# A change to a kernel

A Trainium2 kernel in raw Bass. Each change is traced through the code before it is run; then its result is given, and at the end why.

## The inputs

From the reference program:

~~~python
kernel_name = 'mk_conv_preact_d2_conv_nchw384_r4_25cd39'
_drawn_inputs = setup_inputs
def setup_inputs(seed: int=0):
    np.random.seed(seed)
    _w = jnp.asarray
    def _rec_inputs():
        import jax
        import jax.numpy as jnp
        _gk = jax.random.key(seed)
        x = -0.0002221 + 1 * jax.random.normal(jax.random.fold_in(_gk, 1), (16, 96, 16, 16), jnp.float32)
        return x
    x = _rec_inputs()
    def _L0_conv_setup():
        import jax, jax.numpy as jnp
        import numpy as np
        from jax import lax
        NUM_HEADS = 8
        EPS = 1e-12
        def _l2norm(t):
            n = jnp.sqrt(jnp.sum(t * t, axis=-1, keepdims=True))
            return t / jnp.maximum(n, EPS)
        key = jax.random.key(seed)
        k1, k2, k3, k4 = jax.random.split(key, 4)
        b, c, h, w = (16, 96, 16, 16)
        x = jax.random.normal(k1, (b, c, h, w), dtype=jnp.float32)
        w_qkv = jax.random.normal(k2, (3 * c, c), dtype=jnp.float32) * (1.0 / np.sqrt(c))
        w_dw = jax.random.normal(k3, (3 * c, 1, 3, 3), dtype=jnp.float32) * (1.0 / 3.0)
        w_proj = jax.random.normal(k4, (c, c), dtype=jnp.float32) * (1.0 / np.sqrt(c))
        temperature = jnp.ones((1, NUM_HEADS, 1, 1), dtype=jnp.float32)
        return {'x': x, 'w_qkv': w_qkv, 'w_dw': w_dw, 'w_proj': w_proj, 'temperature': temperature}
    _L0_conv_all = _L0_conv_setup()
    _L0_conv_in = {k: v for k, v in _L0_conv_all.items() if k in ('w_qkv', 'w_dw', 'w_proj', 'temperature')}
    del _L0_conv_all
    def _L1_conv_setup():
        import jax, jax.numpy as jnp
        import numpy as np
        B, C, H, W = (32, 96, 28, 28)
        E, HID, K = (4, 96, 2)
        key = jax.random.key(seed)
        ks = jax.random.split(key, 5)
        x = jax.random.normal(ks[0], (B, C, H, W), jnp.float32)
        gate_w = jax.random.normal(ks[1], (C, E), jnp.float32) * 0.02
        gate_b = jnp.zeros((E,), jnp.float32)
        w1 = jax.random.normal(ks[2], (E, HID, C), jnp.float32) * 0.02
        b1 = jnp.zeros((E, HID), jnp.float32)
        w2 = jax.random.normal(ks[3], (E, C, HID), jnp.float32) * 0.02
        b2 = jnp.zeros((E, C), jnp.float32)
        return {'x': x, 'gate_w': gate_w, 'gate_b': gate_b, 'w1': w1, 'b1': b1, 'w2': w2, 'b2': b2}
    _L1_conv_all = _L1_conv_setup()
    _L1_conv_in = {k: v for k, v in _L1_conv_all.items() if k in ('gate_w', 'gate_b', 'w1', 'b1', 'w2', 'b2')}
    del _L1_conv_all
    return {'x': x, 'L0_conv_w_qkv': _L0_conv_in['w_qkv'], 'L0_conv_w_dw': _L0_conv_in['w_dw'], 'L0_conv_w_proj': _L0_conv_in['w_proj'], 'L0_conv_temperature': _L0_conv_in['temperature'], 'L1_conv_gate_w': _L1_conv_in['gate_w'], 'L1_conv_gate_b': _L1_conv_in['gate_b'], 'L1_conv_w1': _L1_conv_in['w1'], 'L1_conv_b1': _L1_conv_in['b1'], 'L1_conv_w2': _L1_conv_in['w2'], 'L1_conv_b2': _L1_conv_in['b2']}
def setup_inputs(seed=0):
    import zlib
    import numpy as np
    out = dict(_drawn_inputs(seed))
    spreads = {'L0_conv_temperature': (1.0, 0.6),
     'L1_conv_gate_b': (0.0, 0.8),
     'L1_conv_b1': (0.0, 0.335),
     'L1_conv_b2': (0.0, 0.1)}
    factors = {'L1_conv_gate_w': 8.0}
    for name, (base, spread) in spreads.items():
        noise = np.random.default_rng([zlib.crc32(name.encode()), seed]).standard_normal(out[name].shape)
        drawn = base * np.exp(spread * noise) if base else spread * noise
        out[name] = jnp.asarray(drawn.astype(out[name].dtype))
    for name, factor in factors.items():
        out[name] = (out[name] * factor).astype(out[name].dtype)
    return out
~~~

## The kernel

This version passes the check below. Parts that the changes do not touch are left out, as marked.

~~~python
from contextlib import ExitStack
import concourse.bass as bass
from concourse import mybir
ALU = mybir.AluOpType
ACT = mybir.ActivationFunctionType
AX = mybir.AxisListType
F32 = mybir.dt.float32
F16 = mybir.dt.float16
BF16 = mybir.dt.bfloat16
B, C, H, W = 16, 96, 16, 16
HW = H * W
PAIRS = B // 2
T = 2 * HW
TILES = T // 128
TAPS = 9
HEADS = 8
D = C // HEADS
GROUP = C // 32
EXPERTS = 4
ED = EXPERTS * C
MT = ED // 128
QK = 2 * C
GN_EPS = 1e-5
L2_EPS = 1e-12
X_SCALE = 16.0
W_SCALE = 16.0
TINY = 1e-20
TOP_DIFF = 14
URANK = 6
U = 2 * URANK
VP = W + 1
VROWS = 2 * H + 1
PACKS = 6
CONSTS = [("ident", 128), ("avg", C), ("dev", C), ("head", C), ("slot", D), ("tri", 16),
          ("sel", 2), ("part", 3)]
CONST_AT = {}
# ... lines 37 to 40 left out
CONST_W = _at
def build(nc, x, w_qkv, w_dw, w_proj, temperature, gate_w, gate_b, w1, b1, w2, b2, consts, out):
    ctx = ExitStack()
    with ctx:
        def sb(name, shape, dt=F32):
            return ctx.enter_context(nc.sbuf_tensor(name, shape, dt))
        def sem(name):
            return ctx.enter_context(nc.semaphore(name))
        cst = sb("cst", [128, CONST_W])
        def const(name, parts):
            a, b = CONST_AT[name]
            return cst[0:parts, a:b]
        wqkv_sb = sb("wqkv_sb", [C, 3, C])
        wdw_sb = sb("wdw_sb", [C, 3, TAPS])
# ... lines 55 to 74 left out
        wc = sb("wc", [C, TAPS, QK])
        w_a = sb("w_a", [128, TAPS, QK], F16)
        w_b = sb("w_b", [128, TAPS, QK], F16)
        w_c = sb("w_c", [C, 3, QK], F16)
        wv_hi = sb("wv_hi", [C, C], F16)
# ... lines 80 to 99 left out
        x_a = [sb(f"x_a{p}", [128, *grid], F16) for p in range(2)]
        x_b = [sb(f"x_b{p}", [128, *grid], F16) for p in range(2)]
        x_c = [sb(f"x_c{p}", [C, *grid[1:]], F16) for p in range(2)]
        x_lo = [sb(f"x_lo{p}", [C, *grid], F16) for p in range(2)]
# ... lines 104 to 129 left out
        NT = PAIRS * TILES
# ... lines 131 to 168 left out
        bank = [ctx.enter_context(nc.psum_tensor(f"bank{n}", [128, 512], F32)) for n in range(8)]
        qk_ps = bank[0:2]
        v_ps = bank[2]
# ... lines 172 to 176 left out
        MEAN, DEVI, VAR, MIX, LOGIT = 0, 4, 8, 16, 16 + QK
        SQ, RK = QK, QK + 4
        in_w = sem("in_w")
        in_dw = sem("in_dw")
        in_late = sem("in_late")
        in_x = [sem(f"in_x{i}") for i in range(2)]
        in_rest = sem("in_rest")
        ones_set = sem("ones_set")
        pads_set = sem("pads_set")
# ... lines 186 to 188 left out
        wc_full = sem("wc_full")
        wc_hi_set = sem("wc_hi_set")
        wc_lo_set = sem("wc_lo_set")
        wv_set = sem("wv_set")
# ... lines 193 to 210 left out
        lo_mid = sem("lo_mid")
        lo_ready = sem("lo_ready")
        packed = [sem(f"packed{p}") for p in range(2)]
        w_packed = sem("w_packed")
# ... lines 215 to 263 left out
        def wait(eng, s, value):
            if not isinstance(value, int) or value > 0:
                eng.wait_ge(s, value)
        def wait_apart(eng, s, value):
            wait(eng, s, value)
            if not isinstance(value, int):
                eng.sem_inc(passed, 1)
        def pair_packed(pair, parity):
            return 8 * PACKS * (pair - parity) + 16 * PACKS
        def inner(t, dx):
            return t[0:C, dx, :, 1:H + 1, :]
        def window(t, half, dy):
            r = 8 * half + dy
            return t[:, r:r + 8, :].rearrange("c h w -> c (h w)")
        def turns(eng, turn):
            def short(i):
                turn(i, i % 2, i + 1 < PAIRS, 0 <= i < PAIRS, 0 <= i - 1 < PAIRS, 0 <= i - 2 < PAIRS,
                     0 <= i - 3 < PAIRS - 1)
            for i in range(-1, 3):
                short(i)
            with eng.Fori(1, 3) as k:
                turn(2 * k + 1, 1, True, True, True, True, True)
                turn(2 * k + 2, 0, True, True, True, True, True)
            for i in range(7, PAIRS + 2):
                short(i)
        def v_window(dy, dx):
            at = (1 + dy) * VP + 1 + dx
            return v_grid[:, at:at + VROWS * VP].rearrange("c (r w) -> c r w", w=VP)[:, :, 0:W]
        block = ctx.enter_context(nc.Block())
        @block.sync
        def _(eng):
            def load(i, landed):
                eng.dma_start(x_sb[:, i, :].rearrange("c (b t) -> c b t", b=2), x_dram[i]).then_inc(landed, 16)
            def pack(i, par):
                wait_apart(eng, hi_ready, i + 1)
                wait_apart(eng, tile_done, 4 * (i - 1))
                eng.dma_start(x_b[par][0:C], x_a[par][0:C]).then_inc(packed[par], 16)
                wait_apart(eng, lo_ready, i + 1)
                eng.dma_start(x_a[par][C:128], x_lo[par][0:32]).then_inc(packed[par], 16)
                eng.dma_start(x_b[par][C:128], x_lo[par][32:64]).then_inc(packed[par], 16)
                for dx in range(3):
                    eng.dma_start(x_c[par][32 * dx:32 * dx + 32], x_lo[par][64:C, dx]).then_inc(packed[par], 16)
            load(0, in_x[0])
            eng.dma_start(wdw_all[:, :], w_dw[0:QK].rearrange("o a b c -> (o a b c)").unsqueeze(0)
                          .broadcast_to([C, QK * TAPS])).then_inc(in_dw, 16)
            load(1, in_x[1])
            pack(0, 0)
            eng.wait_ge(wc_hi_set, 3)
            eng.dma_start(w_a[C:128, :, :], w_a[0:32, :, :]).then_inc(w_packed, 16)
            eng.dma_start(w_b[C:128, :, :], w_a[32:64, :, :]).then_inc(w_packed, 16)
            for dx in range(3):
                eng.dma_start(w_c[32 * dx:32 * dx + 32, :, :],
                              w_a[64:C, :, :].rearrange("c (y x) o -> c y x o", y=3)[:, :, dx, :]).then_inc(w_packed, 16)
            for dst, src in ((wproj_sb[:, :], w_proj), (gate_w_sb[:, :], gate_w),
                             (w1_sb[:, :, :], w1.rearrange("e d c -> (e d) c")
                              .rearrange("(m p) c -> p m c", p=128)),
                             (w2_sb[:, :].rearrange("p (e d) -> p e d", e=EXPERTS), w2.rearrange("e o d -> o e d")),
                             (b2_sb[:, :], b2),
                             (gate_b_sb[:, :], gate_b.unsqueeze(0).broadcast_to([128, EXPERTS])),
                             (temp_all[:, :], temperature.rearrange("a h b c -> a (h b c)").broadcast_to([C, HEADS]))):
                eng.dma_start(dst, src).then_inc(in_late, 16)
            eng.dma_start(b1_sb[:, :], b1.rearrange("e d -> (e d)").rearrange("(m p) -> p m", p=128),
                          allow_slow_non_contiguous=True).then_inc(in_late, 16)
            for i in range(2, PAIRS):
                load(i, in_rest)
            pack(1, 1)
            with eng.Fori(1, PAIRS // 2) as k:
                for p in range(2):
                    pack(2 * k + p, p)
            with eng.Fori(0, PAIRS // 2) as k:
                for p in range(2):
                    i = 2 * k + p
                    eng.wait_ge(y_taken, i + 1)
                    eng.dma_start(out_dram[i], out_sb[p][:, :].rearrange("c (b t) -> c b t", b=2))\
                       .then_inc(stored[p], 16)
            for p in range(2):
                eng.wait_ge(stored[p], 16 * PAIRS // 2)
        @block.scalar
        def _(eng):
            eng.dma_start(cst[:, :], consts).then_inc(in_c, 16)
            eng.dma_start(wqkv_sb[:, :, :], w_qkv.rearrange("(s o) c -> o s c", s=3)).then_inc(in_w, 16)
            eng.dma_start(wdw_sb[:, :, :], w_dw.rearrange("(s o) a b c -> o s (a b c)", s=3)).then_inc(in_w, 16)
            eng.sem_inc(hid_free, 3)
            def copy_late():
                eng.wait_ge(late_T, 1)
                eng.copy(wprojT[:, :], out_ps[0:C, 0:C])
                eng.copy(w1_hi[:, :, :], hid_ps[1][0:C, 0:ED].rearrange("p (m d) -> p m d", m=MT))
                eng.copy(w2T[:, :, :], hid_ps[2][:, 0:MT * C].rearrange("p (m d) -> p m d", m=MT))\
                   .then_inc(late_set, 1)
            def take_v(i):
                eng.wait_ge(v_ready, i + 1)
                wait(eng, tap_done, 8 * i)
                if isinstance(i, int) and i == 0:
                    eng.wait_ge(pads_set, 1)
                grid = v_grid[:, VP:VP + 2 * (H + 1) * VP].rearrange(
                    "c (b h w) -> c b h w", b=2, w=VP)[:, :, 0:H, 1:W + 1]
                eng.copy(grid, v_ps[0:C, :].rearrange("c (b h w) -> c b h w", b=2, w=W)).then_inc(v_taken, 1)
            def centre_tap(i, par):
                eng.wait_ge(v_taken, i + 1)
                wait(eng, out_done, i - 1)
                if isinstance(i, int) and i == 0:
                    eng.wait_ge(prep, 6)
                eng.activation(v_acc[par][:, :, :], v_window(0, 0), ACT.Copy, scale=v_taps[:, 4:5])\
                   .then_inc(v_init, 1)
            def take_qk(i, b):
                eng.wait_ge(tile_done, TILES * i + 2 * b + 2)
                wait(eng, gram_done, i)
                src = qk_ps[b][:, 0:2 * QK].rearrange("p (t o) -> p t o", t=2)
                eng.copy(qk_sb[:, 2 * b:2 * b + 2, :], src)
                eng.activation(qk_sq[:, 2 * b:2 * b + 2, :], src, ACT.Square).then_inc(qk_taken, 1)
            def relu(m, lo, hi):
                for n in range(lo, hi):
                    eng.wait_ge(hid_done, MT * m + n + 1)
                    eng.activation(hidden[:, m, n, :], hid_ps[n][:, :], ACT.Relu,
                                   bias=b1_sb[:, n:n + 1], scale=w1_back[:, n:n + 1]).then_inc(hid_free, 1)
            def turn(i, par, nxt, conv, att, moe, hid):
# ... lines 380 to 385 left out
                if nxt:
                    eng.wait_ge(norm_done, i + 2)
                    wait(eng, lo_mid, i)
                    for b in range(2):
                        a = eng.activation(xs[q][:, b * HW:(b + 1) * HW], x_sb[:, i + 1, b * HW:(b + 1) * HW],
# ... lines 391 to 395 left out
                        eng.wait_ge(pads_set, i + 2)
                    src = xs[q][:, :].rearrange("c (b h w) -> c b h w", b=2, w=W)
                    eng.copy(inner(x_a[q], 1), src).then_inc(hi_mid, 1)
                    eng.copy(inner(x_a[q], 0)[:, :, :, 1:W], src[:, :, :, 0:W - 1])
                    eng.copy(inner(x_a[q], 2)[:, :, :, 0:W - 1], src[:, :, :, 1:W]).then_inc(hi_ready, 1)
                if att:
                    eng.wait_ge(sc_ready, i)
                    eng.activation(sc_exp[:, :, :], sc_in[:, :, :], ACT.Exp).then_inc(exp_ready, 1)
                if nxt:
                    eng.wait_ge(lo_mid, i + 2)
                    src = inner(x_lo[q], 1)
                    eng.copy(inner(x_lo[q], 0)[:, :, :, 1:W], src[:, :, :, 0:W - 1])
                    eng.copy(inner(x_lo[q], 2)[:, :, :, 0:W - 1], src[:, :, :, 1:W]).then_inc(lo_ready, 1)
                if conv:
                    take_qk(i, 0)
                def xn2_half(b):
                    return eng.activation(xn2[par][:, b * HW:(b + 1) * HW], x_sb[:, i - 2, b * HW:(b + 1) * HW],
                                          ACT.Identity, scale=rstd[:, 2 + b:3 + b], bias=shift[:, 2 + b:3 + b])
# ... lines 414 to 422 left out
                if moe:
                    xn2_half(1).then_inc(xn2_ready, 1)
                    eng.wait_ge(xn2_ready, i - 1)
                    eng.copy(xn2_hi[par][:, :], xn2[par][:, :]).then_inc(xn2_hi_ready, 1)
                if isinstance(i, int) and i == -1:
                    for g in range(3):
                        eng.wait_ge(wc_full, g + 1)
                        eng.copy(w_a[0:C, 3 * g:3 * g + 3, :], wc[:, 3 * g:3 * g + 3, :]).then_inc(wc_hi_set, 1)
                        if g == 0:
                            eng.copy(wv_hi[:, :], v_ps[0:C, 0:C]).then_inc(wv_set, 1)
                if conv:
                    take_qk(i, 1)
                if isinstance(i, int) and i == 0:
# ... lines 436 to 449 left out
        def _(eng):
            eng.memset(mv[:, :, :], 1.0)
            eng.memset(minus_half[:, :], -0.5).then_inc(ones_set, 1)
            eng.memset(x_sb[:, PAIRS, :], 0.0).then_inc(ones_set, 1)
            for p in range(2):
                for t in (x_a[p], x_lo[p]):
                    for row in (0, H + 1):
                        eng.memset(t[0:C, :, :, row, :], 0.0)
                    eng.memset(inner(t, 0)[:, :, :, 0:1], 0.0)
                    z = eng.memset(inner(t, 2)[:, :, :, W - 1:W], 0.0)
                if p == 0:
                    z = eng.memset(v_grid[:, :], 0.0)
                z.then_inc(pads_set, 1)
            eng.memset(ones[:, :], 1.0).then_inc(ones_set, 1)
            def low_parts(i, q):
                wait_apart(eng, hi_mid, i + 2)
                wait_apart(eng, tile_done, 4 * i)
                eng.tensor_tensor(inner(x_lo[q], 1), xs[q][:, :].rearrange("c (b h w) -> c b h w", b=2, w=W),
                                  inner(x_a[q], 1), ALU.subtract).then_inc(lo_mid, 1)
            def turn(i, par, nxt, conv, att, moe, hid):
                q = 1 - par
                if att:
                    sq = qk_sq[:, :, :].rearrange("p (b h) o -> p b h o", b=2)
                    wait_apart(eng, qk_taken, 2 * i)
                    eng.tensor_tensor(sq_sum[:, :, :], sq[:, :, 0, :], sq[:, :, 1, :], ALU.add).then_inc(sq_ready, 1)
                eng.wait_ge(eps_ready, i + 2)
                eng.tensor_tensor(rstd[:, :], var_eps[:, :], minus_half[:, :], ALU.pow).then_inc(rstd_ready, 1)
                if att:
                    eng.wait_ge(norm2_ready, i)
                    eng.tensor_tensor(rnorm[:, :], norm2[:, :], minus_half[:, :], ALU.pow).then_inc(rnorm_ready, 1)
                if nxt:
                    low_parts(i, q)
                if moe:
                    wait_apart(eng, xn2_hi_ready, i - 1)
                    eng.tensor_tensor(xn2_lo[par][:, :], xn2[par][:, :], xn2_hi[par][:, :], ALU.subtract)\
                       .then_inc(xn2_lo_ready, 1)
            turns(eng, turn)
        @block.tensor
        def _(eng):
            def prepare_qkv():
                eng.wait_ge(prep, 5)
                for s in range(3):
                    to = sc_ps[0:C, s * C:(s + 1) * C] if s < 2 else v_ps[0:C, 0:C]
                    mm = eng.transpose(to, wqkv_scaled[:, s, :], const("ident", C)[:, 0:C])
                mm.then_inc(wT_ready, 1)
            def prepare_late():
                eng.wait_ge(w1_step, 4)
                eng.transpose(out_ps[0:C, 0:C], wproj_sb[:, :], const("ident", C)[:, 0:C])
                for m in range(MT):
                    eng.transpose(hid_ps[1][0:C, m * 128:(m + 1) * 128], w1_scaled[:, m, :], const("ident", 128))
                    mm = eng.transpose(hid_ps[2][:, m * C:(m + 1) * C], w2_sb[:, m * 128:(m + 1) * 128],
                                       const("ident", C)[:, 0:C])
                mm.then_inc(late_T, 1)
            def conv_taps(i, par, n, first, last):
                b, half = n // 2, n % 2
                if half == 0 and first == 0:
                    wait(eng, qk_taken, 2 * i + b - 1)
                ps = qk_ps[b][:, half * QK:(half + 1) * QK]
                for t in range(first, last):
                    dy, dx = t // 3, t % 3
                    if t == 0 and n == 0:
                        if isinstance(i, int) and i == 0:
                            eng.wait_ge(w_packed, 16 * 5)
                            eng.wait_ge(wc_lo_set, 3)
                        eng.wait_ge(packed[par], pair_packed(i, par))
                    eng.matmul(ps, window(x_a[par][:, dx, b], half, dy), w_a[:, t, :], start=(t == 0), stop=False,
                               skip_group_check=True)
                    mm = eng.matmul(ps, window(x_b[par][:, dx, b], half, dy), w_b[:, t, :], start=False,
                                    stop=False, skip_group_check=True)
                    if dx == 2:
                        mm = eng.matmul(ps, window(x_c[par][:, b], half, dy), w_c[:, dy, :], start=False,
                                        stop=(t == TAPS - 1), skip_group_check=True)
                if last == TAPS:
                    mm.then_inc(tile_done, 1)
            def norm_means(i):
                eng.wait_ge(mv_ready, i + 2)
                wait(eng, norm_done, i + 1)
                wait(eng, logit_free, i - 1)
                if isinstance(i, int) and i == -1:
                    eng.wait_ge(in_c, 16)
                eng.matmul(small_ps[0:C, MEAN:MEAN + 4], const("avg", C), mv[:, :, 0], start=True, stop=True)
                eng.matmul(small_ps[0:C, DEVI:DEVI + 4], const("dev", C), mv[:, :, 0], start=True, stop=True)\
                   .then_inc(mean_ready, 1)
            def norm_vars(i):
                eng.wait_ge(vd_ready, i + 2)
                eng.matmul(small_ps[0:C, VAR:VAR + 4], const("avg", C), var_dev[:, :], start=True, stop=True)\
                   .then_inc(var_ready, 1)
            def project_v(i, par):
                eng.wait_ge(hi_ready, i + 1)
                eng.wait_ge(lo_mid, i + 1)
                wait(eng, v_taken, i)
                wait(eng, hid_free, MT * (i - 4) + 4)
                if isinstance(i, int) and i == 0:
                    eng.wait_ge(wv_set, 2)
                for n, (wt, xt) in enumerate(((wv_hi, x_a), (wv_lo, x_a), (wv_hi, x_lo))):
                    mm = eng.matmul(v_ps[0:C, :], wt[:, :], inner(xt[par], 1), start=(n == 0), stop=(n == 2))
                mm.then_inc(v_ready, 1)
            def gram(i):
                eng.wait_ge(qk_taken, 2 * i)
                wait(eng, rk_taken, i - 1)
                for b in range(2):
                    for h in range(2):
                        eng.matmul(sc_ps[0:C, b * C:(b + 1) * C], qk_sb[:, 2 * b + h, 0:C],
                                   qk_sb[:, 2 * b + h, C:QK], start=(h == 0), stop=(h == 1))
            def norms(i):
                eng.wait_ge(sq_ready, i)
                if isinstance(i, int) and i == 1:
                    eng.wait_ge(ones_set, 3)
                for b in range(2):
                    for kind in range(2):
                        at = SQ + 2 * kind + b
                        mm = eng.matmul(sc_ps[0:C, at:at + 1], sq_sum[:, b, kind * C:(kind + 1) * C],
                                        ones[:, 0:1], start=True, stop=True)
                mm.then_inc(gram_done, 1)
            def spread_rk(i):
                eng.wait_ge(diag_ready, i)
                eng.matmul(sc_ps[0:C, RK:RK + 2 * D], const("head", C), k_diag[:, :, :].rearrange("p b e -> p (b e)"),
                           start=True, stop=True).then_inc(rk_done, 1)
            def mix_heads(i):
                eng.wait_ge(attn_ready, i)
                eng.wait_ge(norm_done, i + 2)
                if isinstance(i, int) and i == 1:
                    eng.wait_ge(late_set, 1)
                for b in range(2):
                    mm = eng.matmul(small_ps[0:C, MIX + b * C:MIX + (b + 1) * C], attn[:, b, :], wprojT[:, :],
                                    start=True, stop=True)
                mm.then_inc(mix_done, 1)
            def apply_mix(i, par):
                eng.wait_ge(mix_ready, i)
                eng.wait_ge(tap_done, 8 * i)
                wait(eng, x1_done, i - 1)
                for b in range(2):
                    mm = eng.matmul(out_ps[0:C, b * HW:(b + 1) * HW], mix_sb[:, b, :],
                                    v_acc[1 - par][:, b * (H + 1):b * (H + 1) + H, :].rearrange("c h w -> c (h w)"),
                                    start=True, stop=True)
                mm.then_inc(out_done, 1)
            def gate(i, par, att):
                eng.wait_ge(xn2_ready, i - 1)
                if att:
                    eng.wait_ge(mix_ready, i)
                else:
                    eng.wait_ge(norm_done, i + 2)
                for t in range(TILES):
                    mm = eng.matmul(small_ps[:, LOGIT + 4 * t:LOGIT + 4 * t + 4], xn2[par][:, t * 128:(t + 1) * 128],
                                    gate_w_sb[:, :], start=True, stop=True)
                mm.then_inc(gate_done, 1)
            def first(m, par, lo, hi, v_count):
                for n in range(lo, hi):
                    eng.wait_ge(hid_free, MT * m + n + 1)
                    if n == 0:
                        if isinstance(m, int) and m == 0:
                            eng.wait_ge(w1_step, 5)
                        wait(eng, v_taken, v_count)
                        eng.wait_ge(xn2_lo_ready, m + 1)
                    ps = hid_ps[n][:, :]
                    eng.matmul(ps, w1_hi[:, n, :], xn2_hi[par][:, :], start=True, stop=False)
                    eng.matmul(ps, w1_lo[:, n, :], xn2_hi[par][:, :], start=False, stop=False)
                    eng.matmul(ps, w1_hi[:, n, :], xn2_lo[par][:, :], start=False, stop=True).then_inc(hid_done, 1)
            def turn(i, par, nxt, conv, att, moe, hid):
                if conv:
                    project_v(i, par)
                if att:
                    gram(i)
                norm_means(i)
                if conv:
                    conv_taps(i, par, 0, 0, 3)
                if att:
                    norms(i)
                norm_vars(i)
                if conv:
                    conv_taps(i, par, 0, 3, TAPS)
                    conv_taps(i, par, 1, 0, TAPS)
                    conv_taps(i, par, 2, 0, 3)
                if att:
# ... lines 624 to 647 left out
            for r in range(2):
                mm = eng.matmul(small_ps[0:EXPERTS, 16 + r * URANK:16 + (r + 1) * URANK], present[:, r, :],
                                ones[:, 0:URANK], start=True, stop=True)
            mm.then_inc(count_done, 1)
            eng.wait_ge(on_cols_ready, 1)
            eng.wait_ge(x1_done, PAIRS)
            eng.matmul(out_ps[0:U, 0:C], on_cols[:, :], b2_sb[:, :], start=True, stop=True).then_inc(bias_done, 1)
            eng.wait_ge(u_ready, 1)
            eng.wait_ge(rk_taken, PAIRS)
# ... lines 657 to 663 left out
            def coefs(i):
                for m in range(MT):
                    wait_apart(eng, mixed_done, MT * i + m - MT + 1)
                    eng.matmul(bank[m][:, :], spread[:, m * 128:(m + 1) * 128], u_sb[:, bass.ts(i, T)],
                               start=True, stop=True).then_inc(coef_done, 1)
            def second(i, par):
                wait_apart(eng, y_taken, i - 1)
                ps = y_ps[par][0:C, :]
                eng.matmul(ps, bias_u[:, :], u_sb[:, bass.ts(i, T)], start=True, stop=False)
                for m in range(MT):
                    eng.wait_ge(mixed_done, MT * i + m + 1)
                    mm = eng.matmul(ps, w2T[:, m, :], h_mixed[par][:, m, :], start=False, stop=(m == MT - 1))
                mm.then_inc(y_done, 1)
            eng.wait_ge(spread_ready, 1)
            eng.wait_ge(u_taken, 4)
# ... lines 679 to 694 left out
        def _(eng):
            eng.sem_inc(logit_free, 1)
            def prep_scales():
                eng.wait_ge(in_w, 32)
                eng.tensor_reduce(max_w[:, :], wqkv_sb[:, :, :], AX.X, ALU.max, apply_absolute_value=True)
                eng.tensor_reduce(max_dw[:, :], wdw_sb[:, :, :], AX.X, ALU.max, apply_absolute_value=True)\
                   .then_inc(prep, 1)
                eng.wait_ge(prep, 1)
                eng.tensor_tensor(row_max[:, 0:2], max_w[:, 0:2], max_dw[:, 0:2], ALU.mult)
                eng.tensor_copy(row_max[:, 2:3], max_w[:, 2:3]).then_inc(prep, 1)
                eng.wait_ge(prep, 2)
                eng.tensor_scalar(row_max[:, :], row_max[:, :], TINY, 1.0 / W_SCALE, ALU.max, ALU.mult)\
                   .then_inc(prep, 1)
                eng.wait_ge(prep, 3)
                eng.reciprocal(row_scale[:, :], row_max[:, :]).then_inc(prep, 1)
                eng.wait_ge(prep, 4)
                eng.tensor_tensor(wqkv_scaled[:, :, :], wqkv_sb[:, :, :],
                                  row_scale[:, :].unsqueeze(2).broadcast_to([C, 3, C]), ALU.mult).then_inc(prep, 1)
                eng.tensor_scalar(v_taps[:, :], wdw_sb[:, 2, :], row_max[:, 2:3], 1.0 / X_SCALE,
                                  ALU.mult, ALU.mult).then_inc(prep, 1)
            def prep_weights():
                eng.wait_ge(wT_ready, 1)
                eng.wait_ge(in_dw, 16)
                for g in range(3):
                    taps = wdw_all[:, :].rearrange("p (o t) -> p t o", t=TAPS)[:, 3 * g:3 * g + 3, :]
                    eng.tensor_tensor(wc[:, 3 * g:3 * g + 3, :], taps,
                                      sc_ps[0:C, 0:QK].unsqueeze(1).broadcast_to([C, 3, QK]), ALU.mult)\
                       .then_inc(wc_full, 1)
                for g in range(3):
                    eng.wait_ge(wc_hi_set, g + 1)
                    eng.tensor_tensor(w_b[0:C, 3 * g:3 * g + 3, :], wc[:, 3 * g:3 * g + 3, :],
                                      w_a[0:C, 3 * g:3 * g + 3, :], ALU.subtract).then_inc(wc_lo_set, 1)
                    if g == 0:
                        eng.wait_ge(wv_set, 1)
                        eng.tensor_tensor(wv_lo[:, :], v_ps[0:C, 0:C], wv_hi[:, :], ALU.subtract)\
                           .then_inc(wv_set, 1)
            def prep_w1():
                eng.wait_ge(in_late, 16 * 8)
                eng.tensor_reduce(max_w1[:, :], w1_sb[:, :, :], AX.X, ALU.max, apply_absolute_value=True)\
                   .then_inc(w1_step, 1)
                eng.wait_ge(w1_step, 1)
                eng.tensor_scalar(w1_row_max[:, :], max_w1[:, :], TINY, 1.0 / W_SCALE, ALU.max, ALU.mult)\
                   .then_inc(w1_step, 1)
                eng.wait_ge(w1_step, 2)
                eng.tensor_scalar(w1_back[:, :], w1_row_max[:, :], 1.0 / X_SCALE, None, ALU.mult)
                eng.reciprocal(w1_scale[:, :], w1_row_max[:, :]).then_inc(w1_step, 1)
                eng.wait_ge(w1_step, 3)
                eng.tensor_tensor(w1_scaled[:, :, :], w1_sb[:, :, :],
                                  w1_scale[:, :].unsqueeze(2).broadcast_to([128, MT, C]), ALU.mult)\
                   .then_inc(w1_step, 1)
            def prep_late():
                for b in range(2):
                    s = eng.tensor_scalar(floors[:, :, b], row_scale[:, 0:2], L2_EPS * X_SCALE, None, ALU.mult)
                s.then_inc(floors_set, 1)
                eng.wait_ge(floors_set, 1)
                eng.tensor_tensor(floors[:, :, :], floors[:, :, :], floors[:, :, :], ALU.mult).then_inc(floors_set, 1)
                eng.tensor_tensor(temp_own[:, :], temp_all[:, :],
                                  const("head", C).rearrange("p (h e) -> p h e", e=D)[:, :, 0], ALU.mult)\
                   .then_inc(temp_ready, 1)
                eng.wait_ge(temp_ready, 1)
                eng.tensor_reduce(temp_sb[:, :], temp_own[:, :], AX.X, ALU.add).then_inc(temp_ready, 1)
                eng.wait_ge(temp_ready, 2)
                eng.wait_ge(floors_set, 2)
            def x_stats(j):
                for b in range(2):
                    s = eng.bn_stats(stats[:, b, :], x_sb[:, j, b * HW:(b + 1) * HW])
                s.then_inc(x_stats_done, 1)
            def x1_stats(j):
                wait_apart(eng, x1_done, j + 1)
                for b in range(2):
                    s = eng.bn_stats(stats[:, 2 + b, :], x_sb[:, j, b * HW:(b + 1) * HW])
                s.then_inc(x1_stats_done, 1)
            def channel_means(i, nxt, moe):
                if nxt:
                    wait_apart(eng, x_stats_done, i + 2)
                if moe:
                    wait_apart(eng, x1_stats_done, i - 1)
                for b in ((0, 1) if nxt else ()) + ((2, 3) if moe else ()):
                    s = eng.bn_aggr(mv[:, b, :], stats[:, b, :])
                s.then_inc(mv_ready, 1)
            def turn(i, par, nxt, conv, att, moe, hid):
# ... lines 776 to 781 left out
                eng.tensor_tensor(var_dev[:, :], mv[:, :, 1], dev2[:, :], ALU.add).then_inc(vd_ready, 1)
                if att:
                    taps(a, q, 7, 8)
                if isinstance(i, int) and i == -1:
                    prep_scales()
                if isinstance(i, int) and i == 1:
                    prep_late()
                    eng.wait_ge(late_set, 1)
# ... lines 790 to 801 left out
                eng.wait_ge(var_ready, i + 2)
                eng.tensor_scalar(var_eps[:, :], small_ps[0:C, VAR:VAR + 4], GN_EPS, X_SCALE ** -2, ALU.add, ALU.mult)\
                   .then_inc(eps_ready, 1)
                if conv:
                    taps(i, par, 0, 1)
                eng.wait_ge(rstd_ready, i + 2)
                eng.scalar_tensor_tensor(out=shift[:, :], in0=small_ps[0:C, MEAN:MEAN + 4], scalar=-1.0,
                                         in1=rstd[:, :], op0=ALU.mult, op1=ALU.mult).then_inc(norm_done, 1)
                if conv:
                    taps(i, par, 1, 2)
                if att:
                    eng.wait_ge(rnorm_ready, i)
# ... lines 814 to 832 left out
                    eng.tensor_tensor(sc_in[:, :, :], sc_qk[:, :, :], sc_max[:, :].unsqueeze(2).broadcast_to([C, 2, D]),
                                      ALU.subtract).then_inc(sc_ready, 1)
                if isinstance(i, int) and i == -1:
                    eng.wait_ge(in_x[1], 16)
                if isinstance(i, int) and i == 0:
                    eng.wait_ge(in_rest, 16 * (PAIRS - 2))
                ahead = not isinstance(i, int) or i + 2 < PAIRS
                if ahead:
                    x_stats(i + 2)
# ... lines 842 to 855 left out
                    s.then_inc(attn_ready, 1)
                if conv:
                    taps(i, par, 3, 5)
                if isinstance(i, int) and i == -1:
                    prep_weights()
                if isinstance(i, int) and i == 0:
                    prep_w1()
                if conv:
# ... lines 864 to 877 left out
            SM = 8
            OUTER = [(dy, dx) for dy in (-1, 0, 1) for dx in (-1, 0, 1) if (dy, dx) != (0, 0)]
            def taps(i, par, lo, hi):
                if lo == 0:
                    eng.wait_ge(v_init, i + 1)
                for n in range(lo, hi):
                    dy, dx = OUTER[n]
                    t = 3 * (dy + 1) + dx + 1
                    wait(eng, tap_done, 8 * i + n)
                    eng.scalar_tensor_tensor(out=v_acc[par][:, :, :], in0=v_window(dy, dx), scalar=v_taps[:, t:t + 1],
                                             in1=v_acc[par][:, :, :], op0=ALU.mult, op1=ALU.add).then_inc(tap_done, 1)
            eng.wait_ge(in_x[0], 16)
            x_stats(0)
            eng.wait_ge(ones_set, 1)
# ... lines 892 to 894 left out
            def step(ins):
                steps[0] += 1
                ins.then_inc(g_step, 1)
                eng.wait_ge(g_step, steps[0])
# ... lines 899 to 966 left out
            def mix(i, par):
                wait(eng, y_done, i - 1)
                for m in range(MT):
                    eng.wait_ge(coef_done, MT * i + m + 1)
                    eng.tensor_tensor(h_mixed[par][:, m, :], hidden[:, i, m, :], bank[m][:, :], ALU.mult)\
                       .then_inc(mixed_done, 1)
            def add(i, par):
                eng.wait_ge(y_done, i + 1)
                wait(eng, stored[par], 8 * (i - par))
                eng.tensor_tensor(out_sb[par][:, :], x_sb[:, i, :], y_ps[par][0:C, :], ALU.add)\
                   .then_inc(y_taken, 1)
# ... lines 978 to 1007 left out
_INS = ["x", "L0_conv_w_qkv", "L0_conv_w_dw", "L0_conv_w_proj", "L0_conv_temperature", "L1_conv_gate_w",
        "L1_conv_gate_b", "L1_conv_w1", "L1_conv_b1", "L1_conv_w2", "L1_conv_b2"]
def kernel(**inputs):
# ... lines 1011 to 1016 left out
    for name, a in named:
        arrays[f"in_{name}"] = a
        args.append(nc.dram_tensor(f"in_{name}", a.shape, mybir.dt.from_np(a.dtype), kind="ExternalInput").ap())
    out = nc.dram_tensor("out_0", (B, C, H, W), F32, kind="ExternalOutput").ap()
# ... lines 1021 to 1024 left out
~~~

## The check

Each version is built for the chip and then run in the instruction-level simulator with its race detector on. The run must end, and the outputs must be finite and agree with the reference within bounds. A version can fail by a data race, a semaphore race, a deadlock, NaN or inf, wrong values, a read of memory that it has not written, or a refusal by the build. The simulator fills memory that was never written with NaN and refuses most reads of bytes that still belong to an earlier tile. The race detector takes semaphore waits and drains, with what follows from them, as order. Queue order serves between TensorE's matmuls and transposes, except in the row-tile case below; on another engine it does not order a compute instruction's write after an earlier compute instruction's read, whatever the distance. It also counts as data races, when nothing orders them, two engines on one PSUM bank and 32-partition quadrant, reads included; two matmuls from different row tiles of one tiling mode into one bank and quadrant; and two Pool instructions in which different Q7 cores both read or both write the same 16 partitions, the cores being counted from each operand's start partition. A wait on an engine's compute instruction covers its earlier compute instructions. Most reads of SBUF or PSUM bytes last written under another tensor's name are refused, padding included.

## Change 1, to the kernel above

~~~diff
--- before.py
+++ after.py
@@ -30,6 +30,7 @@
 U = 2 * URANK
 VP = W + 1
 VROWS = 2 * H + 1
+PLAIN = 3
 PACKS = 6
 CONSTS = [("ident", 128), ("avg", C), ("dev", C), ("head", C), ("slot", D), ("tri", 16),
           ("sel", 2), ("part", 3)]
@@ -179,7 +180,7 @@
         in_w = sem("in_w")
         in_dw = sem("in_dw")
         in_late = sem("in_late")
-        in_x = [sem(f"in_x{i}") for i in range(2)]
+        in_x = [sem(f"in_x{i}") for i in range(3)]
         in_rest = sem("in_rest")
         ones_set = sem("ones_set")
         pads_set = sem("pads_set")
@@ -304,16 +305,12 @@
                 for dx in range(3):
                     eng.dma_start(x_c[par][32 * dx:32 * dx + 32], x_lo[par][64:C, dx]).then_inc(packed[par], 16)
             load(0, in_x[0])
+            eng.dma_start(wqkv_sb[:, :, :], w_qkv.rearrange("(s o) c -> o s c", s=3)).then_inc(in_w, 16)
+            eng.dma_start(wdw_sb[:, :, :], w_dw.rearrange("(s o) a b c -> o s (a b c)", s=3)).then_inc(in_w, 16)
             eng.dma_start(wdw_all[:, :], w_dw[0:QK].rearrange("o a b c -> (o a b c)").unsqueeze(0)
                           .broadcast_to([C, QK * TAPS])).then_inc(in_dw, 16)
             load(1, in_x[1])
-            pack(0, 0)
-            eng.wait_ge(wc_hi_set, 3)
-            eng.dma_start(w_a[C:128, :, :], w_a[0:32, :, :]).then_inc(w_packed, 16)
-            eng.dma_start(w_b[C:128, :, :], w_a[32:64, :, :]).then_inc(w_packed, 16)
-            for dx in range(3):
-                eng.dma_start(w_c[32 * dx:32 * dx + 32, :, :],
-                              w_a[64:C, :, :].rearrange("c (y x) o -> c y x o", y=3)[:, :, dx, :]).then_inc(w_packed, 16)
+            load(2, in_x[2])
             for dst, src in ((wproj_sb[:, :], w_proj), (gate_w_sb[:, :], gate_w),
                              (w1_sb[:, :, :], w1.rearrange("e d c -> (e d) c")
                               .rearrange("(m p) c -> p m c", p=128)),
@@ -324,7 +321,14 @@
                 eng.dma_start(dst, src).then_inc(in_late, 16)
             eng.dma_start(b1_sb[:, :], b1.rearrange("e d -> (e d)").rearrange("(m p) -> p m", p=128),
                           allow_slow_non_contiguous=True).then_inc(in_late, 16)
-            for i in range(2, PAIRS):
+            pack(0, 0)
+            eng.wait_ge(wc_hi_set, 3)
+            eng.dma_start(w_a[C:128, :, :], w_a[0:32, :, :]).then_inc(w_packed, 16)
+            eng.dma_start(w_b[C:128, :, :], w_a[32:64, :, :]).then_inc(w_packed, 16)
+            for dx in range(3):
+                eng.dma_start(w_c[32 * dx:32 * dx + 32, :, :],
+                              w_a[64:C, :, :].rearrange("c (y x) o -> c y x o", y=3)[:, :, dx, :]).then_inc(w_packed, 16)
+            for i in range(3, PAIRS):
                 load(i, in_rest)
             pack(1, 1)
             with eng.Fori(1, PAIRS // 2) as k:
@@ -341,8 +345,6 @@
         @block.scalar
         def _(eng):
             eng.dma_start(cst[:, :], consts).then_inc(in_c, 16)
-            eng.dma_start(wqkv_sb[:, :, :], w_qkv.rearrange("(s o) c -> o s c", s=3)).then_inc(in_w, 16)
-            eng.dma_start(wdw_sb[:, :, :], w_dw.rearrange("(s o) a b c -> o s (a b c)", s=3)).then_inc(in_w, 16)
             eng.sem_inc(hid_free, 3)
             def copy_late():
                 eng.wait_ge(late_T, 1)
@@ -350,6 +352,12 @@
                 eng.copy(w1_hi[:, :, :], hid_ps[1][0:C, 0:ED].rearrange("p (m d) -> p m d", m=MT))
                 eng.copy(w2T[:, :, :], hid_ps[2][:, 0:MT * C].rearrange("p (m d) -> p m d", m=MT))\
                    .then_inc(late_set, 1)
+            def high_weights(lo, hi):
+                for g in range(lo, hi):
+                    eng.wait_ge(wc_full, g + 1)
+                    eng.copy(w_a[0:C, 3 * g:3 * g + 3, :], wc[:, 3 * g:3 * g + 3, :]).then_inc(wc_hi_set, 1)
+                    if g == 0:
+                        eng.copy(wv_hi[:, :], v_ps[0:C, 0:C]).then_inc(wv_set, 1)
             def take_v(i):
                 eng.wait_ge(v_ready, i + 1)
                 wait(eng, tap_done, 8 * i)
@@ -396,12 +404,16 @@
                         eng.wait_ge(pads_set, i + 2)
                     src = xs[q][:, :].rearrange("c (b h w) -> c b h w", b=2, w=W)
                     eng.copy(inner(x_a[q], 1), src).then_inc(hi_mid, 1)
+                    if isinstance(i, int) and i == -1:
+                        high_weights(0, 1)
                     eng.copy(inner(x_a[q], 0)[:, :, :, 1:W], src[:, :, :, 0:W - 1])
                     eng.copy(inner(x_a[q], 2)[:, :, :, 0:W - 1], src[:, :, :, 1:W]).then_inc(hi_ready, 1)
                 if att:
                     eng.wait_ge(sc_ready, i)
                     eng.activation(sc_exp[:, :, :], sc_in[:, :, :], ACT.Exp).then_inc(exp_ready, 1)
-                if nxt:
+                if isinstance(i, int) and i == -1:
+                    high_weights(1, 3)
+                elif nxt:
                     eng.wait_ge(lo_mid, i + 2)
                     src = inner(x_lo[q], 1)
                     eng.copy(inner(x_lo[q], 0)[:, :, :, 1:W], src[:, :, :, 0:W - 1])
@@ -424,12 +436,6 @@
                     xn2_half(1).then_inc(xn2_ready, 1)
                     eng.wait_ge(xn2_ready, i - 1)
                     eng.copy(xn2_hi[par][:, :], xn2[par][:, :]).then_inc(xn2_hi_ready, 1)
-                if isinstance(i, int) and i == -1:
-                    for g in range(3):
-                        eng.wait_ge(wc_full, g + 1)
-                        eng.copy(w_a[0:C, 3 * g:3 * g + 3, :], wc[:, 3 * g:3 * g + 3, :]).then_inc(wc_hi_set, 1)
-                        if g == 0:
-                            eng.copy(wv_hi[:, :], v_ps[0:C, 0:C]).then_inc(wv_set, 1)
                 if conv:
                     take_qk(i, 1)
                 if isinstance(i, int) and i == 0:
@@ -505,20 +511,32 @@
                 if half == 0 and first == 0:
                     wait(eng, qk_taken, 2 * i + b - 1)
                 ps = qk_ps[b][:, half * QK:(half + 1) * QK]
-                for t in range(first, last):
-                    dy, dx = t // 3, t % 3
-                    if t == 0 and n == 0:
-                        if isinstance(i, int) and i == 0:
-                            eng.wait_ge(w_packed, 16 * 5)
-                            eng.wait_ge(wc_lo_set, 3)
+                if isinstance(i, int) and i == 0 and n < PLAIN:
+                    for t in range(first, last):
+                        dy, dx = t // 3, t % 3
+                        if n == 0 and dx == 0:
+                            eng.wait_ge(wc_hi_set, dy + 1)
+                            eng.wait_ge(wc_lo_set, dy + 1)
+                        hi, lo = (window(x[par][0:C, dx, b], half, dy) for x in (x_a, x_lo))
+                        eng.matmul(ps, hi, w_a[0:C, t, :], start=(t == 0), stop=False, skip_group_check=True)
+                        eng.matmul(ps, hi, w_b[0:C, t, :], start=False, stop=False, skip_group_check=True)
+                        mm = eng.matmul(ps, lo, w_a[0:C, t, :], start=False, stop=(t == TAPS - 1),
+                                        skip_group_check=True)
+                else:
+                    if first == 0 and isinstance(i, int) and i == 0 and n == PLAIN:
+                        eng.wait_ge(w_packed, 16 * 5)
                         eng.wait_ge(packed[par], pair_packed(i, par))
-                    eng.matmul(ps, window(x_a[par][:, dx, b], half, dy), w_a[:, t, :], start=(t == 0), stop=False,
-                               skip_group_check=True)
-                    mm = eng.matmul(ps, window(x_b[par][:, dx, b], half, dy), w_b[:, t, :], start=False,
-                                    stop=False, skip_group_check=True)
-                    if dx == 2:
-                        mm = eng.matmul(ps, window(x_c[par][:, b], half, dy), w_c[:, dy, :], start=False,
-                                        stop=(t == TAPS - 1), skip_group_check=True)
+                    elif first == 0 and n == 0:
+                        eng.wait_ge(packed[par], pair_packed(i, par))
+                    for t in range(first, last):
+                        dy, dx = t // 3, t % 3
+                        eng.matmul(ps, window(x_a[par][:, dx, b], half, dy), w_a[:, t, :], start=(t == 0), stop=False,
+                                   skip_group_check=True)
+                        mm = eng.matmul(ps, window(x_b[par][:, dx, b], half, dy), w_b[:, t, :], start=False,
+                                        stop=False, skip_group_check=True)
+                        if dx == 2:
+                            mm = eng.matmul(ps, window(x_c[par][:, b], half, dy), w_c[:, dy, :], start=False,
+                                            stop=(t == TAPS - 1), skip_group_check=True)
                 if last == TAPS:
                     mm.then_inc(tile_done, 1)
             def norm_means(i):
@@ -610,14 +628,18 @@
                     project_v(i, par)
                 if att:
                     gram(i)
+                start = isinstance(i, int) and i == 0
+                if start:
+                    conv_taps(i, par, 0, 0, TAPS)
                 norm_means(i)
-                if conv:
+                if conv and not start:
                     conv_taps(i, par, 0, 0, 3)
                 if att:
                     norms(i)
                 norm_vars(i)
                 if conv:
-                    conv_taps(i, par, 0, 3, TAPS)
+                    if not start:
+                        conv_taps(i, par, 0, 3, TAPS)
                     conv_taps(i, par, 1, 0, TAPS)
                     conv_taps(i, par, 2, 0, 3)
                 if att:
@@ -707,12 +729,13 @@
                    .then_inc(prep, 1)
                 eng.wait_ge(prep, 3)
                 eng.reciprocal(row_scale[:, :], row_max[:, :]).then_inc(prep, 1)
+            def scale_weights():
                 eng.wait_ge(prep, 4)
                 eng.tensor_tensor(wqkv_scaled[:, :, :], wqkv_sb[:, :, :],
                                   row_scale[:, :].unsqueeze(2).broadcast_to([C, 3, C]), ALU.mult).then_inc(prep, 1)
                 eng.tensor_scalar(v_taps[:, :], wdw_sb[:, 2, :], row_max[:, 2:3], 1.0 / X_SCALE,
                                   ALU.mult, ALU.mult).then_inc(prep, 1)
-            def prep_weights():
+            def combine_weights():
                 eng.wait_ge(wT_ready, 1)
                 eng.wait_ge(in_dw, 16)
                 for g in range(3):
@@ -720,6 +743,7 @@
                     eng.tensor_tensor(wc[:, 3 * g:3 * g + 3, :], taps,
                                       sc_ps[0:C, 0:QK].unsqueeze(1).broadcast_to([C, 3, QK]), ALU.mult)\
                        .then_inc(wc_full, 1)
+            def low_weights(q):
                 for g in range(3):
                     eng.wait_ge(wc_hi_set, g + 1)
                     eng.tensor_tensor(w_b[0:C, 3 * g:3 * g + 3, :], wc[:, 3 * g:3 * g + 3, :],
@@ -728,6 +752,10 @@
                         eng.wait_ge(wv_set, 1)
                         eng.tensor_tensor(wv_lo[:, :], v_ps[0:C, 0:C], wv_hi[:, :], ALU.subtract)\
                            .then_inc(wv_set, 1)
+                        eng.wait_ge(lo_mid, 1)
+                        src = inner(x_lo[q], 1)
+                        eng.tensor_copy(inner(x_lo[q], 0)[:, :, :, 1:W], src[:, :, :, 0:W - 1])
+                        eng.tensor_copy(inner(x_lo[q], 2)[:, :, :, 0:W - 1], src[:, :, :, 1:W]).then_inc(lo_ready, 1)
             def prep_w1():
                 eng.wait_ge(in_late, 16 * 8)
                 eng.tensor_reduce(max_w1[:, :], w1_sb[:, :, :], AX.X, ALU.max, apply_absolute_value=True)\
@@ -782,8 +810,6 @@
                 eng.tensor_tensor(var_dev[:, :], mv[:, :, 1], dev2[:, :], ALU.add).then_inc(vd_ready, 1)
                 if att:
                     taps(a, q, 7, 8)
-                if isinstance(i, int) and i == -1:
-                    prep_scales()
                 if isinstance(i, int) and i == 1:
                     prep_late()
                     eng.wait_ge(late_set, 1)
@@ -802,11 +828,15 @@
                 eng.wait_ge(var_ready, i + 2)
                 eng.tensor_scalar(var_eps[:, :], small_ps[0:C, VAR:VAR + 4], GN_EPS, X_SCALE ** -2, ALU.add, ALU.mult)\
                    .then_inc(eps_ready, 1)
+                if isinstance(i, int) and i == -1:
+                    prep_scales()
                 if conv:
                     taps(i, par, 0, 1)
                 eng.wait_ge(rstd_ready, i + 2)
                 eng.scalar_tensor_tensor(out=shift[:, :], in0=small_ps[0:C, MEAN:MEAN + 4], scalar=-1.0,
                                          in1=rstd[:, :], op0=ALU.mult, op1=ALU.mult).then_inc(norm_done, 1)
+                if isinstance(i, int) and i == -1:
+                    scale_weights()
                 if conv:
                     taps(i, par, 1, 2)
                 if att:
@@ -833,9 +863,12 @@
                     eng.tensor_tensor(sc_in[:, :, :], sc_qk[:, :, :], sc_max[:, :].unsqueeze(2).broadcast_to([C, 2, D]),
                                       ALU.subtract).then_inc(sc_ready, 1)
                 if isinstance(i, int) and i == -1:
-                    eng.wait_ge(in_x[1], 16)
-                if isinstance(i, int) and i == 0:
-                    eng.wait_ge(in_rest, 16 * (PAIRS - 2))
+                    combine_weights()
+                    low_weights(q)
+                if isinstance(i, int) and i <= 0:
+                    eng.wait_ge(in_x[i + 2], 16)
+                if isinstance(i, int) and i == 1:
+                    eng.wait_ge(in_rest, 16 * (PAIRS - 3))
                 ahead = not isinstance(i, int) or i + 2 < PAIRS
                 if ahead:
                     x_stats(i + 2)
@@ -856,8 +889,6 @@
                     s.then_inc(attn_ready, 1)
                 if conv:
                     taps(i, par, 3, 5)
-                if isinstance(i, int) and i == -1:
-                    prep_weights()
                 if isinstance(i, int) and i == 0:
                     prep_w1()
                 if conv:
~~~

### Trace

1. The diff, hunk by hunk.
 - `PLAIN = 3` is added.
 - `in_x` grows to three semaphores.
 - Sync queue: the `wqkv_sb` and `wdw_sb` loads (`in_w`) arrive from the scalar queue, `load(2, in_x[2])` is added, the `in_late` loads move ahead of `pack(0, 0)` and the `w_packed` copies, and `in_rest` covers pairs 3 to 7.
 - Scalar: the weight copies become `high_weights(lo, hi)`. Group 0 sits between `hi_mid` and `hi_ready`. Groups 1 and 2 replace the shifted `x_lo` copies of turn -1.
 - Tensor: tiles n = 0, 1, 2 of pair 0 use partitions 0:96 of `x_a[0]`, `x_lo[0]`, `w_a`, `w_b`. Tile 0 of pair 0 goes ahead of `norm_means(0)`.
 - Vector: `prep_scales` is split and moved, `combine_weights` and `low_weights(q)` run before `x_stats(1)`, and `low_weights` makes the shifted `x_lo` copies and increments `lo_ready`. The waits on `in_x` and `in_rest` shift.

2. Loads. `in_w` still gets 2 x 16 = 32, matching `eng.wait_ge(in_w, 32)`. `x_stats(1)` follows `in_x[1]`, `x_stats(2)` in turn 0 follows `in_x[2]`, and `x_stats(3)` in turn 1 follows `in_rest` at 16 x 5 = 80. Loads 3 to 7 are five DMAs, so 80 is the full total and no partial count can satisfy it. `in_late` keeps eight DMAs and its wait of 128.

3. Can turn -1 lock up? Vector reaches `eps_ready` after `var_ready`, runs `prep_scales`, waits for `rstd_ready` 1 (GpSimd, after `eps_ready` 1), sets `norm_done` 1, then `scale_weights` raises `prep` to 6. The tensor queue's `prepare_qkv` waits for `prep` 5. Its call is in left-out lines, but the printed turn starts with the norms, and the old `prep_scales` already came after the mean results, so a call ahead of `norm_means(-1)` would have hung the passing version. It therefore follows `norm_vars(-1)`, and `wT_ready` arrives. `combine_weights` gives `wc_full` 1..3. Scalar, released by `norm_done` 1, gives `hi_mid` 1, then `wc_hi_set` 1, `wv_set` 1, `hi_ready` 1, `wc_hi_set` 2 and 3. GpSimd gives `lo_mid` 1 after `hi_mid` 1. Vector's waits in `low_weights` on `wc_hi_set` 1, `wv_set` 1, `lo_mid` 1, `wc_hi_set` 2 and 3 all resolve. No cycle appears.

4. `lo_ready` now has two incrementing engines. Can sync's `lo_ready` 1 in `pack(0, 0)` be met by the scalar's increment of turn 0? That increment follows `eng.wait_ge(norm_done, i + 2)`, that is `norm_done` 2, which Vector raises in turn 0 after the whole of its turn -1. The wait covers the earlier copies and their increment, so the value 1 always means Vector's copy.

5. Does `q` in `low_weights(q)` name buffer 0? At i = -1, `par` is 1. Its assignment in Vector's turn is left out; `taps(a, q, 7, 8)` uses it as the other parity, which gives 0. The copies write columns 1:W of slice 0 and 0:W-1 of slice 2, disjoint from GpSimd's column memsets. `lo_mid` 1 covers those memsets and the source slice 1.

6. Reuse of buffer 0. Low parts of turn 1 wait for `tile_done` 4. Tile 3 of pair 0 has n == PLAIN and waits for `w_packed` 80 and `packed[0]` 96 at its first tap, so `tile_done` 4 still implies that pack 0's DMAs have read `x_lo[0]`. The later part of tile 2 and the tile 3 call lie in left-out lines. DMAs into partitions 96:128 of `x_a[0]` and `w_a` may run beside plain matmuls reading 0:96, on disjoint partitions.

7. Legality of the plain matmuls: fp16, K = 96 from partition 0, 128 columns stationary, 192 moving columns, output in the first or second half of one bank. `start` stands only on t = 0. For tile 1 it clears the bank's written bits, as the Trainium skill's PSUM page describes, but tile 0 is then already complete and its data remains. The three products hi·hi, hi·lo and lo·hi per tap equal the packed sum.

8. Who writes each plain operand before tap 0 of tile 0? `w_a[0:C, 0]` has `wc_hi_set` 1. `w_b[0:C, 0]` has `wc_lo_set` 1. `x_a[0]` has `hi_ready` 1, waited in `project_v(0)`. The remaining one is `window(x_lo[par][0:C, dx, b], half, dy)` with dx = 0, whose bytes come from Vector's `eng.tensor_copy(inner(x_lo[q], 0)[:, :, :, 1:W], ...)`.

9. Which tensor wait covers that copy? In `low_weights` the order for g = 0 is: `w_b` subtract with `wc_lo_set` 1, `wv_lo` subtract with `wv_set` 2, wait `lo_mid` 1, copy slice 0, copy slice 2 with `lo_ready` 1. The tensor waits of `project_v(0)` are `hi_ready` 1, `lo_mid` 1 and `wv_set` 2; `v_taken` 0 and `hid_free` -12 emit none. `conv_taps(0, 0, 0, 0, TAPS)` adds no `qk_taken` wait (value -1), then `wc_hi_set` 1 and `wc_lo_set` 1. Every Vector increment among these belongs to an instruction issued before the two copies. `lo_mid` covers slice 1 only. `hi_ready` 1 leads back, through `wc_full` 1, only to Vector's `combine_weights`.

10. Could another wait close it? `norm_means(0)`, with `mv_ready` 2, would cover Vector's whole turn -1, but tile 0 now stands ahead of it. Taps 3 to 5 wait for `wc_lo_set` 2, issued after the copies, so they are ordered. Taps 0 and 2 are not: tap 0 reads slice 0 and tap 2 slice 2 with no `lo_ready` wait in the tensor block's printed lines. The old `packed[par]` wait supplied that link, and it is now absent until tile 3. The left-out tensor lines of turn -1 show nothing either way, though a wait there for a copy of this kind has no printed counterpart.

11. How does it show? After `wv_set` 2 the tensor engine still has three 512-column matmuls, which may let the copies land in time, so values could come out right. If not, unwritten fp16 bytes would be read. The race detector needs only the missing order, which holds on every schedule.

12. Weighing: loads, counts, `lo_ready` and buffer reuse close. The uncovered read of `x_lo[0]` slices 0 and 2 by tile 0's first row of taps, against Vector's `tensor_copy`, remains. A read of unwritten memory is possible on timing only, so the forecast is a data race.

Verdict before the run: it fails with a data race (chance of passing: 5 in 100).

### Result

The version failed with a data race.

~~~text
RaceCondition: Single-core race (core 0)
READ(x_lo0) without proper synchronization with prior op WRITE(x_lo0) which is DVE instruction #21, but this READ is only synchronized with DVE instructions through #20.
Prior Instruction I-1936 : DVE TensorCopy wait:S[lo_mid]>=1 out=[dt.float16@x_lo0_set+17:[[1728, 96], [288, 2], [16, 16], [1, 15]]] in=[dt.float16@x_lo0_set+592:[[1728, 96], [288, 2], [16, 16], [1, 15]]] 
Current Instruction I-749 :  PE Matmult out=[dt.float32@bank0_set:[[512, 128], [1, 192]]] in=[dt.float16@w_a_set:[[1728, 96], [1, 192]], dt.float16@x_lo0_set:[[1728, 96], [1, 128]]] start_tensor_calc=False stop_tensor_calc=False tile_size=(128, 128) tile_position=(0, 0) 
~~~

## Trying a fix

Steps 8 to 10 found this. The READ is tap 0's lo operand on `bank0`, `x_lo0`; the WRITE, DVE #21, is the slice-0 `tensor_copy` after `lo_mid` 1. The tensor waits reach only DVE #20. `lo_ready` 1, on the following slice-2 copy, covers both copies.

~~~diff
--- before.py
+++ after.py
@@ -513,4 +513,6 @@
                 ps = qk_ps[b][:, half * QK:(half + 1) * QK]
                 if isinstance(i, int) and i == 0 and n < PLAIN:
+                    if n == 0 and first == 0:
+                        eng.wait_ge(lo_ready, 1)
                     for t in range(first, last):
                         dy, dx = t // 3, t % 3
~~~

The wait stands before every plain read of `x_lo[0]`, and one queue carries it to tiles 1 and 2. Vector reaches `lo_ready` 1 without any result of tile 0, so no cycle arises. The scalar's later increment follows `norm_done` 2, hence the counted one, so the count is sound. What remains is a fault this race hid, perhaps in reuse of buffer 0 or in left-out lines; that seems unlikely. Chance of passing: 90 in 100.

The patched version passed the check.

The pass confirms that this one wait supplies the missing order; the patched version was not run on a chip. The patch cures the fault and keeps the change whole. Standing ahead of tap 0's first matmul, it also holds back that tap's two products on `hi`, which read nothing of `x_lo[0]`, so their overlap with Vector's two copies is given up. No other printed place needs mending.

## Why change 1 failed

The rule comes from the message and the check: a read must be ordered after another engine's write of the same bytes, and a wait on a compute instruction reaches that instruction, the compute instructions before it on its engine, and whatever these were themselves ordered after, but nothing issued later. Before the change, `packed[par]`, which followed `lo_ready` through the sync queue, protected tile 0. The Trainium skill's architecture page calls unsynchronised concurrent access to one memory a real hazard, so a chip could read stale bytes; not run there.

The trace in hindsight. The forecast was right. Step 9 decided it, by finding every Vector increment that the tensor queue waits on ahead of the two copies; step 10 ruled out `norm_means(0)` and named the lost `packed[par]` link. One number in step 9 is false: "`hid_free` -12". MT is 384 / 128 = 3, so MT * (0 - 4) + 4 = -8; the wait is still not emitted. Its "`lo_mid` covers slice 1 only" is too narrow, since by the check's rule the wait also covers GpSimd's earlier memsets, as step 5 says; neither is the shifted copy. Step 7's "second half of one bank" is inexact: the tiles of one bank use columns 0:192 and 192:384 of its 512. Steps 3, 5, 6 and 10 leaned in part on left-out lines: the place of `prepare_qkv`, the value of `q`, the later tile calls, and turn -1. The message settles the buffer doubt of step 5, since it names `x_lo0`, and shows that no hidden wait covered the copy. Step 11's chance of unwritten bytes stays untested. The patched version's pass bears out steps 3 and 4 as far as the check goes: no lock-up and no race on `lo_ready`.

To carry over. When a change makes an engine read a buffer directly that it formerly reached behind a DMA's semaphore, check for each slice whether the remaining waits reach, directly or through other waits, the last instruction that writes it, not merely an earlier one on the same engine.
